# A change to a kernel

A Trainium2 kernel in Tile for eight cores. Each change is traced through the code before it is run; then its result is given, and at the end why.

## The inputs

From the reference program:

~~~python
kernel_name = 'mk_adj_resnorm_d2_adj_r2_9432c3'
~~~

The reference program's inputs, by name, type and shape, before any split over the cores:

~~~text
x: bfloat16 [5120, 64]
adj: bfloat16 [5120, 5120]
L0_gnn_W_u: bfloat16 [64, 64]
L0_gnn_diag_u: bfloat16 [2048]
L0_gnn_par_u: bfloat16 [2]
L0_gnn_W_i: bfloat16 [64, 64]
L0_gnn_diag_i: bfloat16 [3072]
L0_gnn_par_i: bfloat16 [2]
L0_gnn_ln_gamma: bfloat16 [64]
L0_gnn_ln_beta: bfloat16 [64]
L1_gnn_W: bfloat16 [64, 64]
L1_gnn_b: bfloat16 [64]
~~~

## The kernel

This version passes the check below.

~~~python
from concourse import bass, mybir
BF = mybir.dt.bfloat16
F32 = mybir.dt.float32
ALU = mybir.AluOpType
ACTF = mybir.ActivationFunctionType
ENG = mybir.EngineType
AX = mybir.AxisListType
SHARD = ("core_a", "core_b", "hbm")
GROUPS = [list(range(8))]
EPS = 1e-5
PIECES = ((0, 1), (2, 3), (4,))
G1 = 384
def input_shard_spec():
    return {"x": (SHARD, None), "adj": (None, SHARD)}
def kernel(tc, ins, outs):
    nc = tc.nc
    V, S, T, P, Y = nc.vector, nc.scalar, nc.tensor, nc.gpsimd, nc.sync
    out = outs[0]
    adj = ins["adj"]
    with (
        tc.sbuf_pool(name="big", bufs=1) as big,
        tc.sbuf_pool(name="work", bufs=1) as wk,
        tc.psum_pool(name="ps", bufs=1) as ps,
    ):
        A = big.tile([128, 40, 640], BF, name="A")
        AT = big.tile([128, 5, 40, 128], BF, name="AT")
        eall = big.tile([128, 8, 5 * 65], BF, name="eall")
        recv = [big.tile([128, 8, 128], BF, name="recv0"), big.tile([128, 8, 128], BF, name="recv1"),
                big.tile([128, 9, 64], BF, name="recv2")]
        zall = [big.tile([128, 8, 64], BF, name=f"zall{a}") for a in range(5)]
        gath = [big.tile([n, 8, 256], BF, name=f"gath{i}") for i, n in enumerate((64, 64, 32))]
        def bank(n, shape, dt, name):
            return ps.tile(shape, dt, name=name, tag=f"b{n}")
        xb = wk.tile([128, 5, 64], BF, name="xb")
        d40 = wk.tile([40, 128], BF, name="d40")
        wui = wk.tile([64, 2, 64], BF, name="wui")
        par = wk.tile([128, 4], BF, name="par")
        gd = wk.tile([128, 2, 128], BF, name="gd")
        bb = wk.tile([128, 64], BF, name="bb")
        w1 = wk.tile([128, 128], BF, name="w1")
        xt = wk.tile([128, 3, 128], BF, name="xt")
        def load(g, lo, hi, a0=0, a1=5):
            r0 = 640 * g
            Y.dma_start(out=A[:, 5 * g + a0 : 5 * g + a1, lo:hi],
                        in_=adj[r0 + 128 * a0 : r0 + 128 * a1, lo:hi].rearrange("(a p) c -> p a c", p=128))
        manual = tc.manual_schedule(engines={ENG.PE, ENG.DVE, ENG.Activation, ENG.SP, ENG.Pool})
        manual.__enter__()
        vpid = nc.vector.partition_id()
        P.dma_start(out=d40[0:16, :], in_=ins["L0_gnn_diag_u"][:].rearrange("(r p) -> r p", p=128))
        P.dma_start(out=d40[16:40, :], in_=ins["L0_gnn_diag_i"][:].rearrange("(r p) -> r p", p=128))
        P.dma_start(out=par[:, 0:2], in_=ins["L0_gnn_par_u"][:].partition_broadcast(128))
        idx = wk.tile([128, 136], BF, name="idx")
        P.memset(idx[:], 1.0)
        P.affine_select(idx[:], idx[:], pattern=[[1, 136]], base=-8, channel_multiplier=-1,
                        compare_op=ALU.is_equal, fill=0.0)
        ident = idx[:, 8:136]
        Y.dma_start(out=xb[:], in_=ins["x"][:, :].rearrange("(a p) f -> p a f", p=128))
        load(0, 0, G1)
        Y.dma_start(out=par[:, 2:4], in_=ins["L0_gnn_par_i"][:].partition_broadcast(128))
        Y.dma_start(out=wui[:, 0, :], in_=ins["L0_gnn_W_u"][:, :])
        Y.dma_start(out=wui[:, 1, :], in_=ins["L0_gnn_W_i"][:, :])
        for g in range(1, 4):
            load(g, 0, G1)
        S.preload_act_table(ACTF.Sqrt)
        np_ = len(PIECES)
        coll = tc.collective(
            replica_groups=GROUPS,
            shared_outs=[eall[:], *[r[:, 0:8, :] for r in recv], *[z[:] for z in zall], *[g[:] for g in gath]],
            sems=12,
        )
        cc = coll.__enter__()
        sem_e, sem_g, sem_h, sem_z = cc.sems[0], cc.sems[1:4], cc.sems[4:7], cc.sems[7:12]
        for i, n in enumerate(("L0_gnn_ln_gamma", "L0_gnn_ln_beta")):
            P.dma_start(out=gd[:, i, 0:64], in_=ins[n][:].partition_broadcast(128))
        for r in range(2):
            P.dma_start(out=w1[64 * r : 64 * r + 64, 64 * r : 64 * r + 64], in_=ins["L1_gnn_W"][:, :])
        P.dma_start(out=bb[:], in_=ins["L1_gnn_b"][:].partition_broadcast(128))
        junk = wk.tile([128, 512], BF, name="junk")
        V.memset(junk[:], 0.0)
        idd = wk.tile([40, 2, 40], BF, name="idd")
        V.memset(idd[:], 0.0)
        V.tensor_copy(idd[0:16, 0, :], ident[0:16, 0:40])
        V.tensor_tensor(idd[:, 1, :], ident[0:40, 0:40], idd[:, 0, :], ALU.subtract)
        V.memset(w1[0:64, 64:128], 0.0)
        V.memset(w1[64:128, 0:64], 0.0)
        epsc = wk.tile([128, 1], F32, name="epsc")
        P.memset(epsc[:], EPS)
        cb = wk.tile([128, 128], BF, name="cb")
        om = wk.tile([128, 2], BF, name="om")
        P.memset(cb[:], 0.0)
        P.memset(cb[0:64, 0:64], -1.0 / 64)
        P.memset(cb[64:128, 64:128], -1.0 / 64)
        P.tensor_tensor(cb[:], cb[:], ident, ALU.add)
        P.memset(om[:], 0.0)
        P.memset(om[0:64, 0:1], 1.0)
        P.memset(om[64:128, 1:2], 1.0)
        def warm(n, b=7):
            if n == 0:
                return
            pj = bank(b, [128, 512], F32, "pj")
            for _ in range(n):
                T.matmul(pj[:], lhsT=junk[:, 0:128], rhs=junk[:], start=True, stop=True, skip_group_check=True)
        C1, C2 = [0, 1, 2], [3, 4]
        def transposes(cs, k, b0, b1, defer=False):
            n = len(cs)
            tp = [bank(b, [128, n, 5, 64], BF, "tp") for b in (b0, b1)]
            for ci, c in enumerate(cs):
                for a in range(5):
                    for r in range(2):
                        h = slice(64 * r, 64 * r + 64)
                        T.transpose(tp[r][:, ci, a, :], A[h, 5 * k + a, 128 * c : 128 * c + 128],
                                    ident[h, h], tile_position=(64 * r, 0))
            def evac():
                for r, copy in enumerate((V.tensor_copy, S.copy)):
                    copy(AT[:, cs[0] : cs[-1] + 1, 5 * k : 5 * k + 5, 64 * r : 64 * r + 64], tp[r][:])
            if defer:
                return evac
            evac()
        warm(3)
        pxx = bank(2, [64, 5, 128], BF, "pxx")
        for a in range(5):
            T.transpose(pxx[:, a, :], xb[:, a, :], ident)
        xt5 = wk.tile([64, 5, 128], BF, name="xt5")
        S.copy(xt5[:], pxx[:])
        warm(1)
        pd = bank(0, [128, 2, 40], F32, "pd")
        T.matmul(pd[:], lhsT=d40[:], rhs=idd[:], start=True, stop=True)
        warm(2)
        eown = wk.tile([128, 5, 65], BF, name="eown")
        V.memset(eown[:, :, 64:65], 1.0)
        xm = wk.tile([128, 5], F32, name="xm")
        V.tensor_reduce(xm[:], xb[:], AX.X, ALU.add)
        V.tensor_scalar(xm[:], xm[:], 1.0 / 64, None, ALU.mult)
        xc = wk.tile([128, 5, 64], F32, name="xc")
        V.tensor_tensor(xc[:], xb[:], xm[:].unsqueeze(2).to_broadcast([128, 5, 64]), ALU.subtract)
        wsum = wk.tile([64, 2], F32, name="wsum")
        V.tensor_reduce(wsum[:], wui[:], AX.X, ALU.add)
        pp = wk.tile([128, 2], F32, name="pp")
        V.tensor_tensor(pp[:], par[:, 0:4:2], par[:, 1:4:2], ALU.mult)
        V.tensor_scalar(wsum[:], wsum[:], 1.0 / 64, None, ALU.mult)
        dloc = wk.tile([128, 2, 5], F32, name="dloc")
        def diag(i):
            V.tensor_scalar(dloc[:, i, :], pd[:, i, bass.ds(vpid * 5, 5)], pp[:, i : i + 1], None, ALU.mult)
        diag(0)
        wc = wk.tile([64, 2, 64], BF, name="wc")
        V.tensor_tensor(wc[:], wui[:], wsum[:].unsqueeze(2).to_broadcast([64, 2, 64]), ALU.subtract)
        diag(1)
        pu = bank(1, [128, 5, 64], F32, "pu")
        pi = bank(3, [128, 5, 64], F32, "pi")
        for i, py_ in ((1, pi), (0, pu)):
            for a in range(5):
                T.matmul(py_[:, a, :], lhsT=xt5[:, a, :], rhs=wc[:, i, :], start=True, stop=True, skip_group_check=True)
        ev0 = transposes(C1, 0, 4, 5, True)
        yu = wk.tile([128, 5, 64], F32, name="yu")
        for a in range(5):
            S.activation(yu[:, a, :], pu[:, a, :], ACTF.Copy, scale=dloc[:, 0, a : a + 1])
        for a in range(5):
            V.scalar_tensor_tensor(xc[:, a, :], pi[:, a, :], dloc[:, 1, a : a + 1], xc[:, a, :], ALU.mult, ALU.add)
        V.tensor_tensor(eown[:, :, 0:64], yu[:], xc[:], ALU.add)
        inc = cc.remote_dma_broadcast_einops(
            eall[:], eown[:].rearrange("p a f -> p (a f)"), remote_sem=sem_e, repeat="R p f -> S p R f"
        )
        cc.wait_inc(sem_e, inc, acquire=[eall[:]])
        gate = wk.tile([1, 64], BF, name="gate")
        Y.dma_start(out=gate[:], in_=eown[0:1, 4, 0:64])
        for g in range(4, 8):
            load(g, 0, G1)
        for g in range(8):
            load(g, G1, 640)
        first = [True]
        def pass1(cs, k):
            for a in range(5):
                for c in cs:
                    T.matmul(
                        pt[:, 65 * c : 65 * c + 65], lhsT=A[:, 5 * k + a, 128 * c : 128 * c + 128],
                        rhs=eall[:, k, 65 * a : 65 * a + 65],
                        start=first[0], stop=(k == 7 and a == 4), skip_group_check=True,
                    )
                    first[0] = False
        ev0()
        transposes(C1, 1, 6, 7)
        warm(1, 2)
        transposes(C1, 2, 2, 0)
        warm(3, 1)
        transposes(C1, 3, 4, 5)
        pt = bank(7, [128, 400], F32, "pt")
        t = wk.tile([128, 5, 64], BF, name="t")
        ptv = pt[:, 0:325].rearrange("p (c f) -> p c f", f=65)
        gcol = wk.tile([128, 1], F32, name="gcol")
        bcol = wk.tile([128, 1], F32, name="bcol")
        cwb = wk.tile([128, 2, 128], BF, name="cwb")
        rg = wk.tile([128, 2, 2, 65], BF, name="rg")
        X = wk.tile([128, 5, 64], F32, name="X")
        x2c = wk.tile([128, 5, 65], F32, name="x2c")
        def params_a():
            P.tensor_copy(gd[:, :, 64:128], gd[:, :, 0:64])
            P.tensor_copy(cwb[:, 1, :], cb[:])
            P.memset(rg[:, :, :, 64:65], 0.0)
            P.memset(x2c[:, :, 64:65], (64 * EPS) ** 0.5)
            pg = bank(6, [128, 2, 128], BF, "pg")
            for i in range(2):
                T.transpose(pg[:, i, :], gd[:, i, :], ident)
            pxp = bank(0, [128, 3, 128], BF, "pxp")
            for q in range(3):
                n = 128 if q < 2 else 64
                T.transpose(pxp[0:n, q, :], xb[:].rearrange("p a f -> p (a f)")[:, 128 * q : 128 * q + n], ident)
            pcw = bank(2, [128, 128], F32, "pcw")
            T.matmul(pcw[:], lhsT=cb[:], rhs=w1[:], start=True, stop=True)
            V.tensor_copy(bcol[:], pg[:, 1, 0:1])
            V.tensor_copy(gcol[:], pg[:, 0, 0:1])
            S.activation(xt[:, 0:2, :], pxp[:, 0:2, :], ACTF.Identity, scale=2.0, bias=bcol[:, 0:1])
            S.activation(xt[0:64, 2, :], pxp[0:64, 2, :], ACTF.Identity, scale=2.0, bias=bcol[0:64, 0:1])
            V.tensor_copy(cwb[:, 0, :], pcw[:])
            V.tensor_scalar(rg[:, 1, :, 0:64], pcw[:].rearrange("p (a f) -> p a f", a=2), gcol[:, 0:1], None, ALU.mult)
            P.tensor_scalar(rg[:, 0, :, 0:64], cb[:].rearrange("p (a f) -> p a f", a=2), gcol[:, 0:1], None, ALU.mult)
        def params_b():
            pX = bank(1, [128, 2, 2, 128], F32, "pX")
            pX4 = bank(3, [128, 2, 64], F32, "pX4")
            for q in range(2):
                T.matmul(pX[:, q, :, :], lhsT=xt[:, q, :], rhs=cwb[:], start=True, stop=True, skip_group_check=True)
            T.matmul(pX4[:], lhsT=xt[0:64, 2, :], rhs=cwb[0:64, :, 0:64], start=True, stop=True)
            S.copy(X[:, 0:4, :].rearrange("p (q a) f -> p q (a f)", q=2), pX[:, :, 0, :])
            S.copy(X[:, 4, :], pX4[:, 0, :])
            V.tensor_copy(x2c[:, 0:4, 0:64].rearrange("p (q a) f -> p q a f", q=2), pX[:, :, 1, :].rearrange("p q (a f) -> p q a f", a=2))
            V.tensor_copy(x2c[:, 4, 0:64], pX4[:, 1, :])
            P.memset(recv[2][:, 8, :], 0.0)
        params_a()
        warm(2, 1)
        for k in range(4):
            pass1(C1, k)
            if k == 1:
                params_b()
        for k, (b0, b1) in ((4, (2, 0)), (5, (4, 5)), (6, (1, 3)), (7, (2, 0))):
            transposes(C1, k, b0, b1)
            pass1(C1, k)
        V.tensor_copy(t[:, 0:3, :], ptv[:, 0:3, 0:64])
        ph = {a: bank(a, [128, 8, 64], F32, f"ph{a}") for a in range(2)}
        opened = set()
        def pass2(a, k, cs, last):
            for c in cs:
                T.matmul(ph[a][:, k, :], lhsT=AT[:, c, 5 * k + a, :], rhs=t[:, c, :],
                         start=(a not in opened), stop=(last and k == 7 and c == cs[-1]), skip_group_check=True)
                opened.add(a)
        rot = (5, 6, 2, 3, 4)
        for ks in ((0, 1), (2, 3), (4, 5), (6,), (7,)):
            if 7 in ks:
                pass1(C2, 7)
                V.tensor_copy(t[:, 3:5, :], ptv[:, 3:5, 0:64])
            for k in ks:
                transposes(C2, k, rot[2 * k % 5], rot[(2 * k + 1) % 5])
            if 7 not in ks:
                for k in ks:
                    pass1(C2, k)
            for k in ks:
                for a in range(2):
                    pass2(a, k, C1, False)
        for a in (2, 3, 4):
            ph[a] = bank(a, [128, 8, 64], F32, f"ph{a}")
        hs = [wk.tile([128, 8, 64], BF, name=f"hs{a}") for a in range(5)]
        incs = {}
        def hs_out(a):
            (S.copy if a in (0, 3, 4) else V.tensor_copy)(hs[a][:], ph[a][:])
            dst = recv[a // 2][:, 0:8, 64 * (a % 2) : 64 * (a % 2) + 64]
            inc = cc.remote_dma_broadcast_einops(dst, hs[a][:], remote_sem=sem_h[a // 2], rearrange="R p S f -> S p R f")
            incs[a // 2] = incs.get(a // 2, 0) + inc
            if a in (1, 3, 4):
                cc.wait_inc(sem_h[a // 2], incs[a // 2], acquire=[recv[a // 2][:, 0:8, :]])
        for k in range(7):
            pass2(0, k, C2, False)
        for k in range(4):
            pass2(1, k, C2, False)
        pass2(0, 7, C2, True)
        hs_out(0)
        for k in range(4, 8):
            pass2(1, k, C2, True)
        hs_out(1)
        deg = wk.tile([128, 5], F32, name="deg")
        V.tensor_scalar(deg[:].unsqueeze(2), ptv[:, :, 64:65], 1.0, None, ALU.add)
        pos = wk.tile([128, 5], F32, name="pos")
        V.tensor_scalar(pos[:], deg[:], 0.0, None, ALU.is_gt)
        dinv = wk.tile([128, 5], F32, name="dinv")
        V.tensor_scalar(dinv[:], deg[:], 1e-30, None, ALU.max)
        S.activation(dinv[:], dinv[:], ACTF.Sqrt)
        V.reciprocal(dinv[:], dinv[:])
        V.tensor_tensor(dinv[:], dinv[:], pos[:], ALU.mult)
        def p2(a, ks):
            for k in ks:
                pass2(a, k, C1 + C2, True)
        p2(2, range(8))
        hs_out(2)
        L = [dict() for _ in PIECES]
        def ln_a(i):
            d = L[i]
            pb = d["pb"] = bank((0, 1, 0)[i], [128, 130], F32, "pb")
            pht = pb[:, 0:128]
            for s in range(8):
                src = recv[i][:, s, :] if i < 2 else recv[i][:, s : s + 2, :].rearrange("p s f -> p (s f)")
                T.matmul(pht, lhsT=src, rhs=ident, start=(s == 0), stop=(s == 7))
            for n in ("sq", "htb"):
                d[n] = wk.tile([128, 128], BF, name=f"{n}{i}")
            S.copy(d["htb"][:], pht)
            S.activation(d["sq"][:], pht, ACTF.Square)
        def ln_b(i):
            d, nb = L[i], len(PIECES[i])
            pst = d["pst"] = bank((5, 6, 5)[i], [128, 2, nb, 65], F32, "pst")
            psq = d["pb"][:, 128 : 128 + nb]
            flat = pst[:].rearrange("p w a f -> p w (a f)")
            T.matmul(flat[:, 0, :], lhsT=d["htb"][:], rhs=rg[:, 0, 0:nb, :].rearrange("p a f -> p (a f)"), start=True, stop=True, skip_group_check=True)
            T.matmul(psq, lhsT=d["sq"][:], rhs=om[:, 0:nb], start=True, stop=True, skip_group_check=True)
            T.matmul(flat[:, 1, :], lhsT=d["htb"][:], rhs=rg[:, 1, 0:nb, :].rearrange("p a f -> p (a f)"), start=False, stop=True, skip_group_check=True)
            st = d["st"] = wk.tile([128, 3, nb], F32, name=f"st{i}")
            S.activation(st[:, 0, :], psq, ACTF.Sqrt, bias=epsc[:, 0:1], scale=1.0 / 64)
        def ln_c(i):
            d, pc = L[i], PIECES[i]
            nb, a0, st = len(pc), pc[0], d["st"]
            u = d["u"] = wk.tile([128, nb, 65], F32, name=f"lu{i}")
            q = wk.tile([128, nb, 65], F32, name=f"lq{i}")
            for ai in range(nb):
                V.scalar_tensor_tensor(u[:, ai, :], x2c[:, a0 + ai, :], st[:, 0, ai : ai + 1], d["pst"][:, 0, ai, :],
                                       ALU.mult, ALU.add)
            for ai in range(nb):
                V.scalar_tensor_tensor(q[:, ai, :], u[:, ai, :], 1.0, u[:, ai, :], ALU.mult, ALU.mult,
                                       accum_out=st[:, 2, ai : ai + 1])
        def ln_d(i):
            st = L[i]["st"]
            S.activation(st[:, 1, :], st[:, 2, :], ACTF.Sqrt, scale=1.0 / 64)
        def ln_e(i):
            d, pc = L[i], PIECES[i]
            nb, a0, st = len(pc), pc[0], d["st"]
            yv = d["yv"] = wk.tile([128, nb, 64], F32, name=f"yv{i}")
            for ai in range(nb):
                if ai == 1:
                    V.reciprocal(st[:, 1, :], st[:, 1, :])
                V.scalar_tensor_tensor(yv[:, ai, :], X[:, a0 + ai, :], st[:, 0, ai : ai + 1], d["pst"][:, 1, ai, 0:64],
                                       ALU.mult, ALU.add)
            if nb == 1:
                V.reciprocal(st[:, 1, :], st[:, 1, :])
        def ln_f(i):
            d, pc = L[i], PIECES[i]
            nb = len(pc)
            z = d["z"] = wk.tile([128, nb, 64], BF, name=f"z{i}")
            for ai, a in enumerate(pc):
                V.tensor_scalar(z[:, ai, :], d["yv"][:, ai, :], d["st"][:, 1, ai : ai + 1], dinv[:, a : a + 1], ALU.mult, ALU.mult)
                inc = cc.remote_dma_broadcast_einops(
                    zall[a][:], z[:, ai, :], remote_sem=sem_z[a], repeat="R p f -> S p R f"
                )
                cc.wait_inc(sem_z[a], inc, acquire=[zall[a][:]])
        x1 = wk.tile([128, 5, 64], F32, name="x1")
        def resid(i):
            st = L[i]["st"]
            for ai, a in enumerate(PIECES[i]):
                P.tensor_scalar(x1[:, a, :], L[i]["u"][:, ai, 0:64], st[:, 1, ai : ai + 1], None, ALU.mult)
        pyb = [bank(b, [128, 2, 64], F32, f"py{b}") for b in (3, 4, 7, 2)]
        home = ((0, 0), (1, 0), (2, 0), (0, 1), (3, 0))
        py = [pyb[b][:, i, :] for b, i in home]
        started = set()
        def acc(c, lhsT, rhs, last=False):
            b = home[c][0]
            T.matmul(py[c], lhsT=lhsT, rhs=rhs, start=(b not in started), stop=last, skip_group_check=True)
            started.add(b)
        def own(i):
            for ai, a in enumerate(PIECES[i]):
                acc(a, ident, L[i]["z"][:, ai, :])
        def pass3(a, c, k, last=False):
            acc(c, A[:, 5 * k + a, 128 * c : 128 * c + 128], zall[a][:, k, :], last)
        p2(3, range(3))
        ln_a(0)
        p2(3, range(3, 6))
        ln_b(0)
        p2(3, range(6, 8))
        ln_c(0)
        hs_out(3)
        ln_d(0)
        p2(4, range(8))
        ln_e(0)
        ln_f(0)
        hs_out(4)
        ln_a(1)
        own(0)
        for c in range(4):
            pass3(0, c, 0)
        ln_b(1)
        resid(0)
        ln_c(1)
        ln_d(1)
        ln_e(1)
        for k in range(1, 4):
            for c in range(4):
                pass3(0, c, k)
        ln_a(2)
        ln_f(1)
        for k in range(4, 8):
            for c in range(4):
                pass3(0, c, k)
        for k in range(2):
            for c in range(4):
                pass3(1, c, k)
        ln_b(2)
        resid(1)
        for k in range(2, 8):
            for c in range(4):
                pass3(1, c, k)
        ln_c(2)
        ln_d(2)
        ln_e(2)
        ln_f(2)
        resid(2)
        for a in range(2):
            for k in range(8):
                pass3(a, 4, k)
        own(1)
        for c in range(3):
            for a in (2, 3):
                for k in range(8):
                    pass3(a, c, k)
        own(2)
        fin = wk.tile([128, 5, 64], BF, name="fin")
        fs = wk.tile([128, 4, 5], F32, name="fs")
        def fin_ops(a):
            u = wk.tile([128, 64], F32, name=f"u{a}")
            w = wk.tile([128, 64], F32, name=f"w{a}")
            bn = wk.tile([128, 6], F32, name=f"bn{a}")
            mv = wk.tile([128, 2], F32, name=f"mv{a}")
            f = [fs[:, j, a : a + 1] for j in range(4)]
            def st():
                if a == 2:
                    V.bn_stats(bn[:], u[:])
                    P.tensor_scalar(f[1], f[0], -1.0 / 64, None, ALU.mult)
                else:
                    S.activation(w[:], u[:], ACTF.Square, bias=f[0], scale=-64.0, accum_out=f[2])
                    P.tensor_scalar(f[1], f[0], -1.0 / 64, None, ALU.mult)
            def sq():
                if a == 2:
                    S.activation(f[3], mv[:, 1:2], ACTF.Sqrt, bias=epsc[:, 0:1])
                else:
                    S.activation(f[3], f[2], ACTF.Sqrt, bias=epsc[:, 0:1], scale=1.0 / 64**3)
            return dict(
                u1=lambda: V.scalar_tensor_tensor(u[:], py[a], dinv[:, a : a + 1], bb[:], ALU.mult, ALU.add),
                u2=lambda: V.scalar_tensor_tensor(u[:], u[:], 0.0, x1[:, a, :], ALU.max, ALU.add, accum_out=f[0]),
                st=st,
                ag=lambda: V.bn_aggr(mv[:], bn[:]),
                sq=sq,
                rc=lambda: V.reciprocal(f[3], f[3]),
                fin=lambda: (P if a < 3 else V).tensor_scalar(
                    fin[:, a, :], u[:], f[1], f[3], ALU.add, ALU.mult),
            )
        ov = out[:, :].rearrange("(k n) f -> k n f", k=8)
        def gather(i):
            g, r = i // 2, 32 * (i % 2)
            inc = cc.remote_dma_broadcast_einops(
                gath[g][r : r + 32, :, :], fin[:, i, :], remote_sem=sem_g[g], repeat="R (q j) f -> S q R (j f)", sizes={"j": 4}
            )
            if i in (1, 3, 4):
                cc.wait_inc(sem_g[g], inc * (1 + i % 2), acquire=[gath[g][:]])
                lo, hi = 256 * g, min(256 * g + 256, 640)
                Y.dma_start(out=ov[:, lo:hi, :].rearrange("k (q j) f -> q k (j f)", j=4), in_=gath[g][:])
        fo = [fin_ops(c) for c in range(5)]
        def do(*seq):
            for op, n in seq:
                fo[n][op]()
                if op == "fin":
                    gather(n)
        for c in range(5):
            if c > 2:
                for a in (2, 3):
                    for k in range(8):
                        pass3(a, c, k)
            for k in range(8):
                pass3(4, c, k, k == 7)
            if c == 2:
                do(("u1", 0), ("u1", 1), ("u2", 0), ("st", 0), ("sq", 0), ("u1", 2), ("u2", 1), ("st", 1), ("u2", 2), ("st", 2), ("sq", 1), ("rc", 0), ("fin", 0), ("ag", 2), ("sq", 2))
            elif c == 3:
                do(("u1", 3), ("rc", 1), ("fin", 1), ("u2", 3), ("st", 3), ("sq", 3), ("rc", 2))
            elif c == 4:
                do(("u1", 4), ("u2", 4), ("st", 4), ("sq", 4), ("fin", 2), ("rc", 3), ("fin", 3), ("rc", 4), ("fin", 4))
        coll.__exit__(None, None, None)
        manual.__exit__(None, None, None)
~~~

## The check

Each version is built for the chip and then run in the instruction-level simulator with its race detector on. The run must end, and the outputs must be finite and agree with the reference within bounds. A version can fail by a data race, a semaphore race, a deadlock, NaN or inf, wrong values, a read of memory that it has not written, or a refusal by the build. The simulator fills memory that was never written with NaN and refuses most reads of bytes that still belong to an earlier tile. Tile gives a tile its slot at its first write; tiles of one tag take their slots in the order in which the code first writes them, while other ready work may be reordered; a deadlock over slots is found when the kernel is built.

## Change 1, to the kernel above

~~~diff
--- before.py
+++ after.py
@@ -329,18 +329,14 @@
             nb, a0, st = len(pc), pc[0], d["st"]
             yv = d["yv"] = wk.tile([128, nb, 64], F32, name=f"yv{i}")
             for ai in range(nb):
-                if ai == 1:
-                    V.reciprocal(st[:, 1, :], st[:, 1, :])
                 V.scalar_tensor_tensor(yv[:, ai, :], X[:, a0 + ai, :], st[:, 0, ai : ai + 1], d["pst"][:, 1, ai, 0:64],
                                        ALU.mult, ALU.add)
-            if nb == 1:
-                V.reciprocal(st[:, 1, :], st[:, 1, :])
         def ln_f(i):
             d, pc = L[i], PIECES[i]
             nb = len(pc)
             z = d["z"] = wk.tile([128, nb, 64], BF, name=f"z{i}")
             for ai, a in enumerate(pc):
-                V.tensor_scalar(z[:, ai, :], d["yv"][:, ai, :], d["st"][:, 1, ai : ai + 1], dinv[:, a : a + 1], ALU.mult, ALU.mult)
+                V.tensor_scalar(z[:, ai, :], d["yv"][:, ai, :], d["st"][:, 1, ai : ai + 1], dinv[:, a : a + 1], ALU.divide, ALU.mult)
                 inc = cc.remote_dma_broadcast_einops(
                     zall[a][:], z[:, ai, :], remote_sem=sem_z[a], repeat="R p f -> S p R f"
                 )
@@ -349,7 +345,7 @@
         def resid(i):
             st = L[i]["st"]
             for ai, a in enumerate(PIECES[i]):
-                P.tensor_scalar(x1[:, a, :], L[i]["u"][:, ai, 0:64], st[:, 1, ai : ai + 1], None, ALU.mult)
+                P.tensor_scalar(x1[:, a, :], L[i]["u"][:, ai, 0:64], st[:, 1, ai : ai + 1], None, ALU.divide)
         pyb = [bank(b, [128, 2, 64], F32, f"py{b}") for b in (3, 4, 7, 2)]
         home = ((0, 0), (1, 0), (2, 0), (0, 1), (3, 0))
         py = [pyb[b][:, i, :] for b, i in home]
@@ -440,9 +436,8 @@
                 st=st,
                 ag=lambda: V.bn_aggr(mv[:], bn[:]),
                 sq=sq,
-                rc=lambda: V.reciprocal(f[3], f[3]),
                 fin=lambda: (P if a < 3 else V).tensor_scalar(
-                    fin[:, a, :], u[:], f[1], f[3], ALU.add, ALU.mult),
+                    fin[:, a, :], u[:], f[1], f[3], ALU.add, ALU.divide),
             )
         ov = out[:, :].rearrange("(k n) f -> k n f", k=8)
         def gather(i):
@@ -468,10 +463,10 @@
             for k in range(8):
                 pass3(4, c, k, k == 7)
             if c == 2:
-                do(("u1", 0), ("u1", 1), ("u2", 0), ("st", 0), ("sq", 0), ("u1", 2), ("u2", 1), ("st", 1), ("u2", 2), ("st", 2), ("sq", 1), ("rc", 0), ("fin", 0), ("ag", 2), ("sq", 2))
+                do(("u1", 0), ("u1", 1), ("u2", 0), ("st", 0), ("sq", 0), ("u1", 2), ("u2", 1), ("st", 1), ("u2", 2), ("st", 2), ("sq", 1), ("fin", 0), ("ag", 2), ("sq", 2))
             elif c == 3:
-                do(("u1", 3), ("rc", 1), ("fin", 1), ("u2", 3), ("st", 3), ("sq", 3), ("rc", 2))
+                do(("u1", 3), ("fin", 1), ("u2", 3), ("st", 3), ("sq", 3), ("fin", 2))
             elif c == 4:
-                do(("u1", 4), ("u2", 4), ("st", 4), ("sq", 4), ("fin", 2), ("rc", 3), ("fin", 3), ("rc", 4), ("fin", 4))
+                do(("u1", 4), ("u2", 4), ("st", 4), ("sq", 4), ("fin", 3), ("fin", 4))
         coll.__exit__(None, None, None)
         manual.__exit__(None, None, None)
~~~

### Trace

1. The diff, hunk by hunk.
 - `ln_e`: both `V.reciprocal(st[:, 1, :], st[:, 1, :])` lines go, the `ai == 1` one and the `nb == 1` one. Buffer `st{i}`, row 1.
 - `ln_f`: op0 of the `z` instruction goes from `ALU.mult` to `ALU.divide`; scalars stay `st[:, 1, ai]` and `dinv[:, a]`.
 - `resid`: the Pool `tensor_scalar` into `x1` goes from mult to divide.
 - `fin_ops`: the `rc` entry goes; `fin` is now `ALU.add, ALU.divide` with `f[1]`, `f[3]`. Buffer `fs`, rows 1 and 3.
 - The `do` lists: every `rc` goes, and `("fin", 2)` moves from the c == 4 list to the end of the c == 3 list. That moves `gather(2)`, which touches `gath[1]` and `sem_g[1]`.
 - No tile, tag, bank or shape is added.

2. Row 1 of `st`. Is there a reader that still expects the reciprocal? Writer: `S.activation(st[:, 1, :], st[:, 2, :], ACTF.Sqrt, scale=1.0 / 64)` in `ln_d`. The readers are `ln_f` and `resid`. `ln_c` and `ln_e` read only `st[:, 0, ...]`, and `accum_out` writes row 2. Both readers of row 1 were changed. For piece 0 (nb 2), `z[:, 0, :]` was yv·(1/s)·dinv and is now (yv/s)·dinv. For piece 2 (nb 1) the removed line was the `nb == 1` branch, and the same form holds. Each row-1 reader divides exactly once.

3. Operand direction. `tensor_scalar` applies tensor op scalar: the unchanged code uses `V.tensor_scalar(deg[:].unsqueeze(2), ptv[..], 1.0, None, ALU.add)`, which is symmetric, while `V.tensor_scalar(pos[:], deg[:], 0.0, None, ALU.is_gt)` yields deg > 0 with the tensor on the left. So divide gives yv / s, then times dinv. In `fin` the result is (u + f1) / f3 with f1 = -sum/64, the centred value over the deviation, as before. The direction is right in all three places.

4. Can a divisor be zero or unwritten? For `st[:, 1, :]`: `x2c[:, :, 64:65]` holds (64·EPS)^0.5 and `rg[:, :, :, 64:65]` is 0, so u[:, ai, 64] = (64·EPS)^0.5 · st0, with st0 = Sqrt(psq/64 + EPS) at least about EPS^0.5. Its square enters the sum in row 2, so row 1 is positive. For `f[3]`: each of the two `sq` branches has `bias=epsc[:, 0:1]`, so the value is at least about 0.003. Column a of row 3 is written by `sq` for a = 0, 1, 2, 3, 4: in the c == 2 list for 0, 1 and 2, in c == 3 for 3, in c == 4 for 4. Each precedes its `fin`. The denominators are written and positive.

5. Ordering without the removed instructions. The reciprocals were Vector reads of ScalarE's output, and they carried a wait on ScalarE. Now `ln_f` on Vector reads row 1 straight from the activation, `resid` on Pool reads it too, and `fin` for a < 3 on Pool reads `f[3]` from ScalarE. These are ordinary tile reads, so dependency tracking attaches waits to the new readers themselves; manual scheduling here fixes instruction order, and no hand-written wait was deleted. An in-place write of row 1 also vanished, which leaves one writer fewer. Nothing is unordered.

6. Is `("rc", n)` still called anywhere? c == 2: u1, u1, u2, st, sq, u1, u2, st, u2, st, sq, fin 0, ag 2, sq 2. c == 3: u1 3, fin 1, u2 3, st 3, sq 3, fin 2. c == 4: u1 4, u2 4, st 4, sq 4, fin 3, fin 4. No `rc` remains, so no key error. All five `fin` run once, in the order 0, 1, 2, 3, 4.

7. The earlier `gather(2)`. Does it break semaphore arithmetic? i = 2: g = 1, r = 0, rows 0:32 of `gath[1]`, `remote_sem=sem_g[1]`, no wait. i = 3: g = 1, r = 32, then `wait_inc(sem_g[1], inc * (1 + 1))`. i = 0, 1 use `sem_g[0]`, i = 4 uses `sem_g[2]` with inc·1. The broadcast order 0..4 is the same, and only its distance from the c == 4 work changed. `gath[1]` has no earlier use. The total and the waiter are unchanged.

8. Could the move create a cycle? On Pool the c == 3 order is fin 1, f[1] for a = 3, fin 2. fin 2 needs `u` of 2 and f[1] of 2 (both produced in the c == 2 list) and `f[3]` of 2 from `sq` 2, which needs `ag` 2 on Vector, listed just before it. No c == 4 product is read. `gather(1)` puts its wait before `gather(2)` as before, and every core has issued broadcasts 0 and 1 by then. ScalarE's c == 3 entries do not read fin 2. The order is acyclic.

9. Legality of divide. On Vector the skill page on VectorE names hardware divide ALU operations (`DIVIDE`, in the reciprocal program); it does not list which ops `tensor_scalar` takes, so the evidence is partial. On Pool, the two uses are SBUF only: `u`, `x1`, `fin`, `fs`, `st` are all `wk` tiles, so the PSUM ban is not touched. The Trainium skill does not say whether Pool's `tensor_scalar` takes divide; the GPSIMD page describes Pool kernels as C++ loops on DSP cores. The scalars are F32 `[128, 1]` on both slots, satisfying the same-dtype rule. This point stays the open risk, without a line against it.

10. Accuracy. One divide replaces a reciprocal and a multiply in fp32, so rounding changes by about an ulp before the bf16 store in `z` and `fin`. That is far below bf16 resolution.

11. Weighing. No data-flow fault was found: every reader of the un-inverted deviations was converted, the divisors are bounded away from zero, and the moved gather keeps its counts. The riskiest new access is Pool's `fin` for a = 2 in the c == 3 list, reading `f[3]` from ScalarE; it closes with `("ag", 2), ("sq", 2)` at the end of the c == 2 list. The remaining exposure is a build refusal of divide, chiefly on Pool. The forecast is a pass.

Verdict before the run: it passes the check (chance of passing: 75 in 100).

### Result

The version was refused by the build.

~~~text
AssertionError: tensor_scalar on nc.gpsimd: op0=divide and op1=bypass must each be one of bypass, add, subtract, mult, max, min, is_equal, is_gt, is_ge, is_le, is_lt, the Pool engine's TENSOR_SCALAR op set (neuron-cc: NCC_IXCG966 "Instruction engine check failed (Pool)"; a bit-vector op pair is a Vector-engine-only form there, NCC_IBIR766). not_equal and the bit-vector ops run on nc.vector.tensor_scalar; divide, pow, mod and abs_max on neither engine's tensor_scalar
~~~

## Why change 1 failed

Another version passed the same check. Against the failing version (the hunks that bear on the fault; one other is left out):

~~~diff
--- before.py
+++ after.py
@@ -329,14 +329,18 @@
             nb, a0, st = len(pc), pc[0], d["st"]
             yv = d["yv"] = wk.tile([128, nb, 64], F32, name=f"yv{i}")
             for ai in range(nb):
+                if ai == 1:
+                    V.reciprocal(st[:, 1, :], st[:, 1, :])
                 V.scalar_tensor_tensor(yv[:, ai, :], X[:, a0 + ai, :], st[:, 0, ai : ai + 1], d["pst"][:, 1, ai, 0:64],
                                        ALU.mult, ALU.add)
+            if nb == 1:
+                V.reciprocal(st[:, 1, :], st[:, 1, :])
         def ln_f(i):
             d, pc = L[i], PIECES[i]
             nb = len(pc)
             z = d["z"] = wk.tile([128, nb, 64], BF, name=f"z{i}")
             for ai, a in enumerate(pc):
-                V.tensor_scalar(z[:, ai, :], d["yv"][:, ai, :], d["st"][:, 1, ai : ai + 1], dinv[:, a : a + 1], ALU.divide, ALU.mult)
+                V.tensor_scalar(z[:, ai, :], d["yv"][:, ai, :], d["st"][:, 1, ai : ai + 1], dinv[:, a : a + 1], ALU.mult, ALU.mult)
                 inc = cc.remote_dma_broadcast_einops(
                     zall[a][:], z[:, ai, :], remote_sem=sem_z[a], repeat="R p f -> S p R f"
                 )
@@ -345,7 +349,7 @@
         def resid(i):
             st = L[i]["st"]
             for ai, a in enumerate(PIECES[i]):
-                P.tensor_scalar(x1[:, a, :], L[i]["u"][:, ai, 0:64], st[:, 1, ai : ai + 1], None, ALU.divide)
+                P.tensor_scalar(x1[:, a, :], L[i]["u"][:, ai, 0:64], st[:, 1, ai : ai + 1], None, ALU.mult)
         pyb = [bank(b, [128, 2, 64], F32, f"py{b}") for b in (3, 4, 7, 2)]
         home = ((0, 0), (1, 0), (2, 0), (0, 1), (3, 0))
         py = [pyb[b][:, i, :] for b, i in home]
@@ -436,8 +440,9 @@
                 st=st,
                 ag=lambda: V.bn_aggr(mv[:], bn[:]),
                 sq=sq,
+                rc=lambda: V.reciprocal(f[3], f[3]),
                 fin=lambda: (P if a < 3 else V).tensor_scalar(
-                    fin[:, a, :], u[:], f[1], f[3], ALU.add, ALU.divide),
+                    fin[:, a, :], u[:], f[1], f[3], ALU.add, ALU.mult),
             )
         ov = out[:, :].rearrange("(k n) f -> k n f", k=8)
         def gather(i):
~~~

The message names the pair: Pool `tensor_scalar`, op0=divide, op1=bypass. Only `P.tensor_scalar(x1[:, a, :], L[i]["u"][:, ai, 0:64], st[:, 1, ai : ai + 1], None, ALU.divide)` in `resid` has that form, the `None` second scalar giving the bypass. `resid(0)`, piece 0, a = 0, is the first such call. The deciding rule comes from the message: Pool's set is bypass, add, subtract, mult, max, min and the five comparisons, so divide is refused whatever the data.

Two more divides stood in the version. `ln_f` had `ALU.divide, ALU.mult` on Vector, and `fin` had `ALU.add, ALU.divide`, on Pool for a < 3 and on Vector for a = 3 and 4. `ln_f(0)` is written ahead of `resid(0)`, yet the report is about Pool. The message also says that divide runs on neither engine's `tensor_scalar`; a refusal of the Vector lines was not run.

The repair is a cure. It puts `ALU.mult` back in all three places and restores the `V.reciprocal` calls in `ln_e` and the `rc` entry, so a product with the inverse again stands for the quotient.

On a chip. The build refuses this version, so no program exists and nothing reaches a chip.

The trace in hindsight. Step 9 reached the place and let it go: "This point stays the open risk, without a line against it." The absence of a rule was taken as room for a pass, although divide is new to both engines' `tensor_scalar` in this kernel. The printed kernel gives it no support: its Pool and Vector `tensor_scalar` calls use add, mult, max and is_gt, and every quotient by a computed divisor is formed by `V.reciprocal` followed by a multiply, even where one divide would be shorter. The step's Vector evidence was also weak, since the page describes `DIVIDE` as an ALU operation inside the `Reciprocal` program, which says nothing of `tensor_scalar`.

Step 8 also misreads `cc.wait_inc`: here it holds no engine and makes later accesses of the acquired `gath` tile wait. Its claim that every core has issued broadcasts 0 and 1 by then has no line behind it; the acyclic finding does not need either.

To carry over. When a change gives `tensor_scalar` a new ALU op, check that op against the op set of each engine that runs the line, Pool's being the short list in the message. A divide inside the reciprocal program does not make divide a `tensor_scalar` op.
